# A change to a kernel

A Trainium2 kernel in raw Bass. Each change is traced through the code before it is run; then its result is given, and at the end why.

## The inputs

From the reference program:

~~~python
kernel_name = 'mk_prb_d1_jaxref_r8_14e9fd'
_drawn_inputs = setup_inputs
def setup_inputs(seed: int=0):
    np.random.seed(seed)
    _w = jnp.asarray
    def _L0_attn_setup():
        import jax, jax.numpy as jnp
        import numpy as np
        B, T = (4, 256)
        D_MODEL = 128
        N_HEADS = 8
        HEAD_DIM = 32
        KV_LRANK = 64
        def _orthogonalize_per_head(w):
            chunks = w.reshape(N_HEADS, HEAD_DIM, D_MODEL)
            def ns(m):
                A = m @ m.T
                Bm = 1.5 * jnp.eye(HEAD_DIM, dtype=m.dtype) - 0.5 * A
                return Bm @ m
            return jax.vmap(ns)(chunks).reshape(w.shape)
        key = jax.random.key(seed)
        ks = jax.random.split(key, 6)
        def lin(k, out_dim, in_dim):
            bound = 1.0 / np.sqrt(in_dim)
            return jax.random.uniform(k, (out_dim, in_dim), jnp.float32, -bound, bound)
        Wq = _orthogonalize_per_head(lin(ks[0], N_HEADS * HEAD_DIM, D_MODEL))
        return {'x': jax.random.normal(ks[1], (B, T, D_MODEL), jnp.float32), 'Wq': Wq, 'Wkv_down': lin(ks[2], KV_LRANK, D_MODEL), 'Wk_up': lin(ks[3], N_HEADS * HEAD_DIM, KV_LRANK), 'Wv_up': lin(ks[4], N_HEADS * HEAD_DIM, KV_LRANK), 'Wo': lin(ks[5], D_MODEL, N_HEADS * HEAD_DIM)}
    _L0_attn_in = _L0_attn_setup()
    def _L0_ffn_setup():
        import jax, jax.numpy as jnp
        import numpy as np
        TOP_K = 2
        key = jax.random.key(seed)
        ks = jax.random.split(key, 5)
        B, T, D, F, E = (2, 256, 128, 512, 8)
        x = jax.random.normal(ks[0], (B, T, D), dtype=jnp.float32)
        router_w = jax.random.normal(ks[1], (D, E + 1), dtype=jnp.float32) * 0.02
        router_b = jax.random.normal(ks[2], (E + 1,), dtype=jnp.float32) * 0.02
        w1 = jax.random.normal(ks[3], (E, D, F), dtype=jnp.float32) * 0.02
        w2 = jax.random.normal(ks[4], (E, F, D), dtype=jnp.float32) * 0.02
        return {'x': x, 'router_w': router_w, 'router_b': router_b, 'w1': w1, 'w2': w2}
    _L0_ffn_in = _L0_ffn_setup()
    _d = {'L0_attn_x': _L0_attn_in['x'], 'L0_attn_Wq': _L0_attn_in['Wq'], 'L0_attn_Wkv_down': _L0_attn_in['Wkv_down'], 'L0_attn_Wk_up': _L0_attn_in['Wk_up'], 'L0_attn_Wv_up': _L0_attn_in['Wv_up'], 'L0_attn_Wo': _L0_attn_in['Wo'], 'L0_ffn_router_w': _L0_ffn_in['router_w'], 'L0_ffn_router_b': _L0_ffn_in['router_b'], 'L0_ffn_w1': _L0_ffn_in['w1'], 'L0_ffn_w2': _L0_ffn_in['w2']}
    _x0 = _d['L0_attn_x']
    _d['L0_attn_x'] = jax.random.normal(jax.random.fold_in(jax.random.key(seed), 1), (4, 1024, 128), dtype=_x0.dtype)
    del _x0
    return _d
def setup_inputs(seed=0):
    import zlib
    import numpy as np
    out = dict(_drawn_inputs(seed))
    spreads = {}
    factors = {'L0_attn_Wq': 7.567,
     'L0_attn_Wkv_down': 7.632,
     'L0_attn_Wk_up': 7.562,
     'L0_attn_Wv_up': 6.046,
     'L0_attn_Wo': 6.062,
     'L0_ffn_router_b': 36.296,
     'L0_ffn_w1': 45.68,
     'L0_ffn_w2': 41.517,
     'L0_ffn_router_w': 8.0}
    for name, (base, spread) in spreads.items():
        noise = np.random.default_rng([zlib.crc32(name.encode()), seed]).standard_normal(out[name].shape)
        drawn = base * np.exp(spread * noise) if base else spread * noise
        out[name] = jnp.asarray(drawn.astype(out[name].dtype))
    for name, factor in factors.items():
        out[name] = (out[name] * factor).astype(out[name].dtype)
    return out
~~~

## The kernel

This version passes the check below. Parts that the changes do not touch are left out, as marked.

~~~python
import concourse.bass as bass
from concourse import mybir
from contextlib import ExitStack
B, T, D = 4, 1024, 128
H, HD, R = 8, 32, 64
E, F = 8, 512
N = B * T
W = 512
CH = N // W
TILES = N // 128
G = 4
KC = T // 128
FC = F // 128
E1 = E + 1
EPS = 1e-5
SCALE = HD ** -0.5
fp32 = mybir.dt.float32
f32r = mybir.dt.float32r
ALU = mybir.AluOpType
ACT = mybir.ActivationFunctionType
AX = mybir.AxisListType
MAXES = [("max", u) for u in range(G * 4 * 2)] + [("turn", 0)]
def projections(latent):
    lat = [("latent", j) for j in range(2)] if latent else []
    return lat + [(k, j) for j in range(2) for k in ("q", "k")] + [("v", j) for j in range(2)]
def cut(units, sizes):
    out, at = [], 0
    for s in sizes:
        out.append(units[at:at + s])
        at += s
    assert at == len(units)
    return out
def group_steps(g, last):
    nxt = [] if last and g == 1 else projections(latent=(g == 1))
    maxes = cut(MAXES, [5, 0, 4, 6, 6, 6, 6, 0])
    maxes[1], maxes[2] = nxt[:-2], nxt[-2:] + maxes[2]
    return maxes + ([[]] * 8 if last and g == 1 else cut(MAXES, [5, 5, 5, 5, 5, 5, 3, 0]))
def between(units):
    return [units[len(units) * j // 5:len(units) * (j + 1) // 5] for j in range(5)]
PROLOGUE = projections(latent=True) + MAXES
BATCH = [u for g in range(2) for s in group_steps(g, False) for u in s]
AUX_BATCH = len(BATCH)
assert AUX_BATCH % 2 == 0
TURNS = [n for n, u in enumerate(BATCH) if u[0] == "turn"]
LAST_SPLIT = [PROLOGUE.index(("q", 1))] + [n for n, u in enumerate(BATCH) if u == ("q", 1)]
def build(nc, xn_d, xT_d, wqT_d, wdT_d, wkT_d, wvT_d, woT_d, rw_d, rb_d, w1_d, w2_d, out_d):
    gates_d = nc.dram_tensor("gates_d", (E1 * TILES, 128), fp32, kind="Internal").ap()
    ctx = ExitStack()
    with ctx:
        def sb(name, shape, dt=fp32, at=ctx):
            return at.enter_context(nc.sbuf_tensor(name, shape, dt))
        def sem(name):
            return ctx.enter_context(nc.semaphore(name))
        ident = sb("ident", [128, 128])
        ones = sb("ones", [128, HD])
        xhi = sb("xhi", [D, N], f32r)
        xlo = sb("xlo", [D, N], f32r)
        acc = sb("acc", [D, N])
# ... lines 59 to 66 left out
        wo = sb("wo", [128, 2, D])
# ... lines 68 to 88 left out
        w1_hi = sb("w1_hi", [D, 2, F], f32r, at=early)
        w1_lo = sb("w1_lo", [D, 2, F], f32r, at=early)
# ... lines 91 to 98 left out
        qst = [sb(f"qst{i}", [3 * HD + 1, 2, G, W], f32r) for i in range(2)]
        kst = [sb(f"kst{i}", [3 * HD + 1, G, T], f32r) for i in range(2)]
# ... lines 101 to 106 left out
        P = [sb(f"P{i}", [128, G, W]) for i in range(4)]
# ... lines 108 to 112 left out
        rden = sb("rden", [128, W])
        on = sb("on", [128, W])
        ps = [ctx.enter_context(nc.psum_tensor(f"ps{i}", [128, 2, W], fp32)) for i in range(2)]
        aux = [ctx.enter_context(nc.psum_tensor(f"aux{i}", [128, W], fp32)) for i in range(2)]
        ps_o = ctx.enter_context(nc.psum_tensor("ps_o", [128, W], fp32))
        ps_d = ctx.enter_context(nc.psum_tensor("ps_d", [128, W], fp32))
        x_in = [sem(f"x_in{i}") for i in range(4)]
# ... lines 120 to 129 left out
        xlo_set = sem("xlo_set")
# ... lines 131 to 133 left out
        rec_done = sem("rec_done")
# ... lines 135 to 137 left out
        gates_turned = sem("gates_turned")
        gatesT_set = sem("gatesT_set")
# ... lines 140 to 145 left out
        gelu_done = sem("gelu_done")
        hlo_done = sem("hlo_done")
        down_done = sem("down_done")
        yg_done = sem("yg_done")
# ... lines 150 to 152 left out
        aux_ready = sem("aux_ready")
        aux_free = [sem(f"aux_free{i}") for i in range(2)]
# ... lines 155 to 158 left out
        st_ready = sem("st_ready")
        exp_done = sem("exp_done")
        pv_done = sem("pv_done")
        psum_done = sem("psum_done")
        den_done = sem("den_done")
        o_copied = sem("o_copied")
        on_done = sem("on_done")
        wo_done = sem("wo_done")
        attn_added = sem("attn_added")
        out_done = sem("out_done")
        PAIRS = E // 2
        ITEMS = 2 * CH
        STACK = 16 * 6 * G
        CONSTS = 16 * 10
        def split3(out, w_hi, w_lo, m_hi, m_lo, start, stop):
            nc.tensor.matmul(out, w_hi, m_lo, start=start, stop=False)
            nc.tensor.matmul(out, w_lo, m_hi, start=False, stop=False)
            return nc.tensor.matmul(out, w_hi, m_hi, start=False, stop=stop)
        def sections(eng, batch):
            batch(0, True, False)
            with eng.Fori(1, B - 1) as b:
                batch(b, False, False)
            batch(B - 1, False, True)
        def aux_at(b, local):
            return len(PROLOGUE) + AUX_BATCH * b + local
        def aux_bank(local):
            return (len(PROLOGUE) + local) % 2
        def aux_turn(b, local):
            return (AUX_BATCH // 2) * b + (len(PROLOGUE) + local) // 2
        def wait_unit_read(eng, b, local):
            eng.wait_ge(aux_free[aux_bank(local)], aux_turn(b, local) + 1)
        block = ctx.enter_context(nc.Block())
        @block.sync
        def _(sp):
# ... lines 193 to 213 left out
            def load_weights(e):
                sp.wait_ge(w_split, e)
                sp.dma_start(w1_f[:, :], w1_d[bass.ds(e, 1)].rearrange("e d f -> d (e f)")).then_inc(w_in, 16)
                sp.dma_start(w2_f[:, :, :],
                             w2_d[bass.ds(e, 1)].rearrange("e (c p) d -> p (e c) d", p=128)).then_inc(w_in, 16)
            def pair(p, last):
                for j in range(2):
                    if not (last and j == 1):
                        load_weights(2 * p + j + 1)
                if not last:
                    for j in range(2):
                        sp.wait_ge(yg_done, 2 + ITEMS * p + CH * (j + 1))
                        sp.dma_start(gbc[:, j, :], rows[bass.ds(2 * p + j + 2, 1)].rearrange("e n -> (e n)")
                                     .partition_broadcast(128)).then_inc(gbc_in[j], 16)
# ... lines 228 to 230 left out
            def stack(b, unit, n, par, old):
                for k in range(2):
                    wait_unit_read(sp, b, unit + k)
                if old:
                    sp.wait_ge(st_ready, 32 * n - 32)
                for h in range(G):
                    rows = slice(HD * h, HD * (h + 1))
                    for r, src in enumerate((k_hi, k_lo, k_hi)):
                        sp.dma_start(kst[par][HD * r:HD * (r + 1), h, :].bitcast(fp32),
                                     src[rows, :].bitcast(fp32)).then_inc(stacked[par], 16)
                    for r, src in enumerate((q_hi, q_hi, q_lo)):
                        sp.dma_start(qst[par][HD * r:HD * (r + 1), :, h, :].bitcast(fp32),
                                     src[rows, :].rearrange("p (a w) -> p a w", a=2)
                                     .bitcast(fp32)).then_inc(stacked[par], 16)
            def max_row(b, unit, k):
                wait_unit_read(sp, b, unit)
                par, half = (k % 4) // 2, k % 2
                sp.dma_start(qst[par][3 * HD:3 * HD + 1, half, :, :].rearrange("p h w -> p (h w)").bitcast(fp32),
                             maxT[:, k % 2, :].bitcast(fp32)).then_inc(max_in[k % 2], 16)
            def store(b):
                for half in range(2):
                    sp.wait_ge(attn_added, 4 * b + 3 + half)
                    at = T * b + W * half
                    sp.dma_start(out_d[:, bass.ds(at, W)], acc[:, bass.ds(at, W)]).then_inc(out_done, 16)
            sp.wait_ge(stack_ones, 2)
            stack(0, LAST_SPLIT[0] - len(PROLOGUE), 0, 0, False)
            max_row(0, -1, 0)
            def batch(b, first, last):
                stack(b, LAST_SPLIT[1], 2 * b + 1, 1, not first)
                max_row(b, TURNS[0], 1)
                max_row(b, TURNS[1], 2)
                if not first:
                    store(b - 1)
                if not last:
                    stack(b, LAST_SPLIT[2], 2 * b + 2, 0, True)
                max_row(b, TURNS[2] - (8 if last else 0), 3)
                if not last:
                    max_row(b, TURNS[3], 4)
            sections(sp, batch)
            store(B - 1)
            sp.wait_ge(out_done, 16 * CH)
        @block.gpsimd
        def _(pool):
# ... lines 274 to 282 left out
            def add_gated(m, i):
                pool.wait_ge(yg_done, 3 + m)
                cols = slice(W * i, W * (i + 1))
                nc.gpsimd.tensor_tensor(acc[:, cols], acc[:, cols], yg[:, i % 2, :], ALU.add).then_inc(yg_added, 1)
# ... lines 287 to 312 left out
            def pair_sum(i, k, j):
                J = 4 * i + j
                pool.wait_ge(exp_done, 16 * i + 4 * j + 4)
                if not (k == "first" and j == 0):
                    pool.wait_ge(den_done, J)
                a, c = P[(2 * j) % 4], P[(2 * j + 1) % 4]
                nc.gpsimd.tensor_tensor(Psum[:, :, :], a[:, :, :], c[:, :, :], ALU.add).then_inc(psum_done, 1)
            def batch(b, first, last):
                for k in range(4):
                    for j in range(4):
                        pair_sum(4 * b + k, "first" if first and k == 0 else k, j)
            sections(pool, batch)
        @block.scalar
        def _(act):
# ... lines 327 to 339 left out
            nc.scalar.copy(gatesT[:, :, :],
                           ps_d[0:3 * TILES, 0:384].rearrange("r (a t) -> r a t", a=3)).then_inc(gatesT_set, 1)
            def gelu(p, k):
                m = ITEMS * p + k
                for c in range(FC):
                    u = FC * m + c
                    act.wait_ge(up_done, u + 1)
                    if c == 0:
                        act.wait_ge(down_done, m + 1)
                    act.wait_ge(hlo_done, u + 1)
                    src = ps[c // 2][:, c % 2, :]
                    nc.scalar.activation(h_hi[:, k % 2, c, :], src, ACT.Gelu)
                    nc.scalar.activation(hf[:, c % 2, :], src, ACT.Gelu).then_inc(gelu_done, 1)
# ... lines 353 to 355 left out
            def exps(b, first, last):
                local, proj = 0, 0
                for g in range(2):
                    n = 2 * b + g
                    for s, units in enumerate(group_steps(g, last)):
                        i, c = 2 * n + s // 8, s % 8
                        for hp in range(2):
                            u = 16 * i + 2 * c + hp
                            act.wait_ge(st_ready, u + 1)
                            if not (first and g == 0 and s < 4):
                                act.wait_ge(pv_done, 8 * i + c - 3)
                                act.wait_ge(psum_done, 4 * i + c // 2 - 1)
                            nc.scalar.activation(P[c % 4][:, 2 * hp:2 * hp + 2, :], ps[hp][:, :, :], ACT.Exp,
                                                 scale=SCALE).then_inc(exp_done, 1)
                        if c == 0 and not (first and g == 0 and s == 0):
                            copy_o(i - 1, first and g == 0 and s == 8)
                        for kind, j in units:
                            project(b, g + 1, kind, j, aux_at(b, local), aux_bank(local))
                            local += 1
            def copy_o(i, start):
                act.wait_ge(pv_done, 8 * i + 8)
                if not start:
                    act.wait_ge(on_done, i)
                nc.scalar.copy(oT[:, :], ps_o[:, :]).then_inc(o_copied, 1)
            def project(b, g, kind, j, at, bank):
                cols, par = slice(W * j, W * (j + 1)), g % 2
                if kind not in ("q", "k", "latent", "v"):
                    return
                act.wait_ge(aux_ready, at + 1)
                if kind in ("q", "k"):
                    if j == 0 and b is not None:
                        act.wait_ge(stacked[1 - par], STACK * (b + 1))
                    dst = q_hi if kind == "q" else k_hi
                    nc.scalar.copy(dst[:, cols], aux[bank][:, :]).then_inc(hi_done, 1)
                elif kind == "latent":
                    nc.scalar.copy(lat[:, cols], aux[bank][0:R, :]).then_inc(aux_free[bank], 1)
                else:
                    nc.scalar.copy(v[par][:, 4 * j:4 * j + 4, :],
                                   aux[bank][:, :].rearrange("p (t d) -> p t d", t=4)).then_inc(aux_free[bank], 1)
            act.wait_ge(stack_ones, 2)
            for at, (kind, j) in enumerate(PROLOGUE):
                project(None, 0, kind, j, at, at % 2)
# ... lines 398 to 402 left out
        def _(dve):
            links = [0]
            def link(ins):
                links[0] += 1
                ins.then_inc(chain, 1)
                dve.wait_ge(chain, links[0])
# ... lines 409 to 486 left out
            def pair(p, last):
                for k in range(ITEMS):
                    m = ITEMS * p + k
                    for c in range(FC):
                        dve.wait_ge(gelu_done, 4 + FC * m + c + 1)
                        nc.vector.tensor_tensor(h_lo[:, k % 2, c, :], hf[:, c % 2, :],
                                                h_hi[:, k % 2, c, :].bitcast(fp32), ALU.subtract).then_inc(hlo_done, 1)
                    if k:
                        gate(p, k - 1)
                    if k % CH == 2 and not (last and k > CH):
                        split_weights(2 * p + k // CH + 1, (k // CH + 1) % 2)
                gate(p, ITEMS - 1)
# ... lines 499 to 502 left out
            def unit(b, g, k, kind, j, at, local):
                bank = aux_bank(local)
                if kind in ("max", "turn"):
                    dve.wait_ge(aux_ready, at + 1)
                if kind == "max":
                    nc.vector.reduce_max(halfmax[:, k % 2, j // 2, j % 2:j % 2 + 1], aux[bank][:, :],
                                         AX.X).then_inc(aux_free[bank], 1)
                    if j == 2 * 4 * G - 1:
                        wait_unit_read(dve, b, local - 1)
                        wait_unit_read(dve, b, local)
                        nc.vector.tensor_tensor(qmax[:, k % 2, :], halfmax[:, k % 2, :, 0], halfmax[:, k % 2, :, 1],
                                                ALU.max).then_inc(qmax_done, 1)
                elif kind == "turn":
                    if not (isinstance(b, int) and b == 0 and k < 2):
                        dve.wait_ge(max_in[k % 2], 16 * (2 * b + k // 2))
                    nc.vector.tensor_scalar(maxT[:, k % 2, :], aux[bank][0:G * 4, 0:128], -1.0, None,
                                            ALU.mult).then_inc(aux_free[bank], 1)
                elif kind in ("q", "k"):
                    hi, lo = (q_hi, q_lo) if kind == "q" else (k_hi, k_lo)
                    dve.wait_ge(hi_done, 4 * (2 * b + g) + 2 * j + (1 if kind == "q" else 2))
                    cols = slice(W * j, W * (j + 1))
                    nc.vector.tensor_tensor(lo[:, cols], aux[bank][:, :], hi[:, cols].bitcast(fp32),
                                            ALU.subtract).then_inc(aux_free[bank], 1)
            def normalise(i):
                dve.wait_ge(den_done, 4 * i + 4)
                nc.vector.reciprocal(rden[:, :], ps_d[:, :]).then_inc(rec_done, 1)
                dve.wait_ge(rec_done, i + 1)
                dve.wait_ge(o_copied, i + 1)
                nc.vector.tensor_tensor(on[:, :], oT[:, :], rden[:, :], ALU.mult).then_inc(on_done, 1)
            def add(i, at):
                dve.wait_ge(wo_done, i + 1)
                cols = bass.ds(at, W)
                nc.vector.tensor_tensor(acc[:, cols], acc[:, cols], ps_d[:, :], ALU.add).then_inc(attn_added, 1)
            def batch(b, first, last):
                local = 0
                for g in range(2):
                    n = 2 * b + g
                    for s, units in enumerate(group_steps(g, last)):
                        i, c, kb = 2 * n + s // 8, s % 8, 2 * g + s // 8
                        for kind, j in units:
                            unit(b, g + 1, kb + 1, kind, j, aux_at(b, local), local)
                            local += 1
                        if first and kb == 0:
                            continue
                        if c == 2:
                            normalise(i - 1)
                        if c == 3:
                            at = T * b + W * ((kb - 1) % 2) if kb else T * b - W
                            add(i - 1, at)
            dve.wait_ge(stack_ones, 2)
            for at, (kind, j) in enumerate(PROLOGUE):
                unit(0, 0, 0, kind, j, at, at - len(PROLOGUE))
            sections(dve, batch)
            normalise(4 * B - 1)
            add(4 * B - 1, N - W)
        @block.tensor
        def _(pe):
# ... lines 560 to 575 left out
            for a in range(3):
                last = nc.tensor.transpose(ps_d[0:3 * TILES, 128 * a:128 * a + 128],
# ... lines 578 to 580 left out
            def up(p, k):
                m, i, par = ITEMS * p + k, k % CH, k // CH
                if i == 0:
                    pe.wait_ge(w_split, 2 * p + par + 1)
                cols = slice(W * i, W * (i + 1))
                for c in range(FC):
                    pe.wait_ge(gelu_done, FC * m + c + 1)
                    w = slice(128 * c, 128 * c + 128)
                    split3(ps[c // 2][:, c % 2, :], w1_hi[:, par, w], w1_lo[:, par, w], xhi[:, cols], xlo[:, cols],
                           True, True).then_inc(up_done, 1)
            def down(p, k):
                m, par = ITEMS * p + k, k // CH
                pe.wait_ge(yg_done, m + 1)
                for c in range(FC):
                    pe.wait_ge(hlo_done, 2 + FC * m + c + 1)
                    last = split3(aux[k % 2][:, :], w2_hi[:, par, c, :], w2_lo[:, par, c, :], h_hi[:, k % 2, c, :],
                                  h_lo[:, k % 2, c, :], c == 0, c == FC - 1)
                last.then_inc(down_done, 1)
# ... lines 599 to 604 left out
            def unit(b, g, k, kind, j, local, start):
                out, par, b_of = aux[aux_bank(local)], g % 2, b + g // 2
                if not start:
                    wait_unit_read(pe, b, local - 2)
# ... lines 609 to 618 left out
                elif kind == "turn":
                    pe.wait_ge(qmax_done, 4 * b + k + 1)
                    nc.tensor.transpose(out[0:G * 4, 0:128], qmax[:, k % 2, :], ident[:, :]).then_inc(aux_ready, 1)
                elif kind == "latent":
                    toks = bass.ds(T * b_of + W * j, W)
# ... lines 624 to 639 left out
            def scores(b, i, k, c, hp, start):
                gp, half = k // 2, k % 2
                if not start:
                    pe.wait_ge(exp_done, 16 * i + 2 * c + hp - 1)
                if c == 0 and hp == 0:
                    pe.wait_ge(max_in[k % 2], 16 * (2 * b + k // 2 + 1))
                for x_ in range(2):
                    hh = 2 * hp + x_
                    last = nc.tensor.matmul(ps[hp][:, x_, :], kst[gp][:, hh, 128 * c:128 * c + 128],
                                            qst[gp][:, half, hh, :], start=True, stop=True)
                last.then_inc(st_ready, 1)
            def values(i, k, c, start):
                pe.wait_ge(exp_done, 16 * i + 2 * c + 2)
                gp = k // 2
                if c == 0:
                    if not start:
                        pe.wait_ge(o_copied, i)
                for h in range(G):
                    rows = slice(HD * h, HD * (h + 1))
                    last = nc.tensor.matmul(ps_o[rows, :], v[gp][:, c, rows], P[c % 4][:, h, :], start=(c == 0),
                                            stop=(c == KC - 1), skip_group_check=True)
                last.then_inc(pv_done, 1)
            def denominators(i, j, start):
                pe.wait_ge(psum_done, 4 * i + j + 1)
                if j == 0 and not start:
                    pe.wait_ge(attn_added, i)
                for h in range(G):
                    rows = slice(HD * h, HD * (h + 1))
                    last = nc.tensor.matmul(ps_d[rows, :], ones[:, :], Psum[:, h, :], start=(j == 0), stop=(j == 3),
                                            skip_group_check=True)
                last.then_inc(den_done, 1)
            def output(i, k):
                pe.wait_ge(on_done, i + 1)
                nc.tensor.matmul(ps_d[:, :], wo[:, k // 2, :], on[:, :], start=True, stop=True).then_inc(wo_done, 1)
            def lagging(i, k, c, first):
                k1 = (k - 1) % 4
                if c == 0:
                    if not first:
                        values(i - 1, k1, KC - 1, False)
                else:
                    values(i, k, c - 1, first)
                if c == 3 and not first:
                    output(i - 1, k1)
            def sums(i, k, c, first):
                if c in (4, 6):
                    denominators(i, c // 2 - 2, first)
                if c in (0, 2) and not first:
                    denominators(i - 1, c // 2 + 2, False)
            def batch(b, first, last):
                local = 0
                for g in range(2):
                    n = 2 * b + g
                    for s, units in enumerate(group_steps(g, last)):
                        i, c, k = 2 * n + s // 8, s % 8, 2 * g + s // 8
                        def beside(us):
                            nonlocal local
                            for kind, j in us:
                                unit(b, g + 1, k + 1, kind, j, local, False)
                                local += 1
                        places = between(units)
                        beside(places[0])
                        scores(b, i, k, c, 0, first and s == 0 and g == 0)
                        beside(places[1])
                        scores(b, i, k, c, 1, first and s == 0 and g == 0)
                        beside(places[2])
                        lagging(i, k, c, first and k == 0)
                        beside(places[3])
                        sums(i, k, c, first and k == 0)
                        beside(places[4])
            for at, (kind, j) in enumerate(PROLOGUE):
                if at < 2:
                    pe.wait_ge(yg_done, 2 + E * CH)
                unit(0, 0, 0, kind, j, at - len(PROLOGUE), at < 2)
# ... lines 713 to 717 left out
            output(i, 3)
def kernel(L0_attn_x, L0_attn_Wq, L0_attn_Wkv_down, L0_attn_Wk_up, L0_attn_Wv_up, L0_attn_Wo, L0_ffn_router_w,
# ... lines 720 to 738 left out
    ins = [nc.dram_tensor(k, a.shape, mybir.dt.from_np(a.dtype), kind="ExternalInput").ap()
           for k, a in arrays.items()]
    out = nc.dram_tensor("outT", (D, N), fp32, kind="ExternalOutput").ap()
# ... lines 742 to 745 left out
~~~

## The check

Each version is built for the chip and then run in the instruction-level simulator with its race detector on. The run must end, and the outputs must be finite and agree with the reference within bounds. A version can fail by a data race, a semaphore race, a deadlock, NaN or inf, wrong values, a read of memory that it has not written, or a refusal by the build. The simulator fills memory that was never written with NaN and refuses most reads of bytes that still belong to an earlier tile.

## Change 1, to the kernel above

~~~diff
--- before.py
+++ after.py
@@ -19,6 +19,7 @@
 ALU = mybir.AluOpType
 ACT = mybir.ActivationFunctionType
 AX = mybir.AxisListType
+AB = 3
 MAXES = [("max", u) for u in range(G * 4 * 2)] + [("turn", 0)]
 def projections(latent):
     lat = [("latent", j) for j in range(2)] if latent else []
@@ -32,17 +33,30 @@
     return out
 def group_steps(g, last):
     nxt = [] if last and g == 1 else projections(latent=(g == 1))
-    maxes = cut(MAXES, [5, 0, 4, 6, 6, 6, 6, 0])
-    maxes[1], maxes[2] = nxt[:-2], nxt[-2:] + maxes[2]
-    return maxes + ([[]] * 8 if last and g == 1 else cut(MAXES, [5, 5, 5, 5, 5, 5, 3, 0]))
-def between(units):
-    return [units[len(units) * j // 5:len(units) * (j + 1) // 5] for j in range(5)]
+    one = cut(MAXES, [5, 0, 5, 6, 6, 5, 6, 0])
+    one[1], one[2] = nxt[:-2], nxt[-2:] + one[2]
+    two = [[] for _ in range(8)] if last and g == 1 else cut(MAXES, [4, 4, 5, 5, 5, 5, 5, 0])
+    for steps in (one, two):
+        steps[5] = [("out", 0)] + steps[5]
+    return one + two
 PROLOGUE = projections(latent=True) + MAXES
-BATCH = [u for g in range(2) for s in group_steps(g, False) for u in s]
-AUX_BATCH = len(BATCH)
-assert AUX_BATCH % 2 == 0
-TURNS = [n for n, u in enumerate(BATCH) if u[0] == "turn"]
-LAST_SPLIT = [PROLOGUE.index(("q", 1))] + [n for n, u in enumerate(BATCH) if u == ("q", 1)]
+AUX_BATCH = sum(len(s) for g in range(2) for s in group_steps(g, False))
+assert AUX_BATCH % AB == 0
+def numbered(first, last):
+    at = len(PROLOGUE) - (not first)
+    for g in range(2):
+        for s, units in enumerate(group_steps(g, last)):
+            k, out = 2 * g + s // 8, []
+            for kind, j in units:
+                if not (first and k == 0 and kind == "out"):
+                    out.append((kind, j, at))
+                    at += 1
+            yield g, k, s % 8, out
+LAST_OUT = max(no for _, _, _, us in numbered(False, True) for _, _, no in us) + 1
+def places(units):
+    return [units[len(units) * j // 6:len(units) * (j + 1) // 6] for j in range(6)]
+def find(first, last, kind, j, k):
+    return next(no for _, kk, _, us in numbered(first, last) for t, jj, no in us if (t, jj, kk) == (kind, j, k))
 def build(nc, xn_d, xT_d, wqT_d, wdT_d, wkT_d, wvT_d, woT_d, rw_d, rb_d, w1_d, w2_d, out_d):
     gates_d = nc.dram_tensor("gates_d", (E1 * TILES, 128), fp32, kind="Internal").ap()
     ctx = ExitStack()
@@ -112,10 +126,11 @@
         oT = sb("oT", [128, W])
         rden = sb("rden", [128, W])
         on = sb("on", [128, W])
-        ps = [ctx.enter_context(nc.psum_tensor(f"ps{i}", [128, 2, W], fp32)) for i in range(2)]
-        aux = [ctx.enter_context(nc.psum_tensor(f"aux{i}", [128, W], fp32)) for i in range(2)]
+        st = [ctx.enter_context(nc.psum_tensor(f"st{i}", [128, W], fp32)) for i in range(3)]
+        aux = [ctx.enter_context(nc.psum_tensor(f"aux{i}", [128, W], fp32)) for i in range(AB)]
         ps_o = ctx.enter_context(nc.psum_tensor("ps_o", [128, W], fp32))
         ps_d = ctx.enter_context(nc.psum_tensor("ps_d", [128, W], fp32))
+        up_ps = st + [ps_d]
         x_in = [sem(f"x_in{i}") for i in range(4)]
         res_in = sem("res_in")
         const_in = sem("const_in")
@@ -151,7 +166,7 @@
         same_a = sem("same_a")
         stack_ones = sem("stack_ones")
         aux_ready = sem("aux_ready")
-        aux_free = [sem(f"aux_free{i}") for i in range(2)]
+        aux_free = [sem(f"aux_free{i}") for i in range(AB)]
         hi_done = sem("hi_done")
         qmax_done = sem("qmax_done")
         stacked = [sem(f"stacked{i}") for i in range(2)]
@@ -163,8 +178,6 @@
         den_done = sem("den_done")
         o_copied = sem("o_copied")
         on_done = sem("on_done")
-        wo_done = sem("wo_done")
-        attn_added = sem("attn_added")
         out_done = sem("out_done")
         PAIRS = E // 2
         ITEMS = 2 * CH
@@ -179,14 +192,11 @@
             with eng.Fori(1, B - 1) as b:
                 batch(b, False, False)
             batch(B - 1, False, True)
-        def aux_at(b, local):
-            return len(PROLOGUE) + AUX_BATCH * b + local
-        def aux_bank(local):
-            return (len(PROLOGUE) + local) % 2
-        def aux_turn(b, local):
-            return (AUX_BATCH // 2) * b + (len(PROLOGUE) + local) // 2
-        def wait_unit_read(eng, b, local):
-            eng.wait_ge(aux_free[aux_bank(local)], aux_turn(b, local) + 1)
+        ST = G * KC
+        def units_read(b, no):
+            return AUX_BATCH // AB * b + no // AB + 1
+        def wait_unit_read(eng, b, no):
+            eng.wait_ge(aux_free[no % AB], units_read(b, no))
         block = ctx.enter_context(nc.Block())
         @block.sync
         def _(sp):
@@ -228,11 +238,10 @@
             with sp.Fori(0, PAIRS - 1) as p:
                 pair(p, False)
             pair(PAIRS - 1, True)
-            def stack(b, unit, n, par, old):
-                for k in range(2):
-                    wait_unit_read(sp, b, unit + k)
-                if old:
-                    sp.wait_ge(st_ready, 32 * n - 32)
+            def held(value):
+                return value if isinstance(value, int) else sp.snap(value)
+            def stack(b, no, par):
+                wait_unit_read(sp, b, no)
                 for h in range(G):
                     rows = slice(HD * h, HD * (h + 1))
                     for r, src in enumerate((k_hi, k_lo, k_hi)):
@@ -242,32 +251,35 @@
                         sp.dma_start(qst[par][HD * r:HD * (r + 1), :, h, :].bitcast(fp32),
                                      src[rows, :].rearrange("p (a w) -> p a w", a=2)
                                      .bitcast(fp32)).then_inc(stacked[par], 16)
-            def max_row(b, unit, k):
-                wait_unit_read(sp, b, unit)
+            def max_row(b, no, k):
+                wait_unit_read(sp, b, no)
                 par, half = (k % 4) // 2, k % 2
                 sp.dma_start(qst[par][3 * HD:3 * HD + 1, half, :, :].rearrange("p h w -> p (h w)").bitcast(fp32),
                              maxT[:, k % 2, :].bitcast(fp32)).then_inc(max_in[k % 2], 16)
-            def store(b):
-                for half in range(2):
-                    sp.wait_ge(attn_added, 4 * b + 3 + half)
-                    at = T * b + W * half
-                    sp.dma_start(out_d[:, bass.ds(at, W)], acc[:, bass.ds(at, W)]).then_inc(out_done, 16)
+            def store(b, no, half):
+                at = T * b + W * half if half == 0 or no == LAST_OUT else T * b - W
+                at, count = held(at), held(units_read(b, no))
+                sp.wait_ge(aux_free[no % AB], count)
+                sp.dma_start(out_d[:, bass.ds(at, W)], acc[:, bass.ds(at, W)]).then_inc(out_done, 16)
             sp.wait_ge(stack_ones, 2)
-            stack(0, LAST_SPLIT[0] - len(PROLOGUE), 0, 0, False)
-            max_row(0, -1, 0)
+            stack(0, PROLOGUE.index(("k", 1)), 0)
+            max_row(0, len(PROLOGUE) - 1, 0)
             def batch(b, first, last):
-                stack(b, LAST_SPLIT[1], 2 * b + 1, 1, not first)
-                max_row(b, TURNS[0], 1)
-                max_row(b, TURNS[1], 2)
+                def no(kind, j, k):
+                    return find(first, last, kind, j, k)
+                stack(b, no("k", 1, 0), 1)
+                max_row(b, no("turn", 0, 0), 1)
                 if not first:
-                    store(b - 1)
+                    store(b, no("out", 0, 0), 1)
+                max_row(b, no("turn", 0, 1), 2)
                 if not last:
-                    stack(b, LAST_SPLIT[2], 2 * b + 2, 0, True)
-                max_row(b, TURNS[2] - (8 if last else 0), 3)
+                    stack(b, no("k", 1, 2), 0)
+                max_row(b, no("turn", 0, 2), 3)
+                store(b, no("out", 0, 3), 0)
                 if not last:
-                    max_row(b, TURNS[3], 4)
+                    max_row(b, no("turn", 0, 3), 4)
             sections(sp, batch)
-            store(B - 1)
+            store(B - 1, LAST_OUT, 1)
             sp.wait_ge(out_done, 16 * CH)
         @block.gpsimd
         def _(pool):
@@ -312,7 +324,7 @@
                 nc.gpsimd.memset(kst[i][3 * HD:3 * HD + 1, :, :].bitcast(fp32), 1.0).then_inc(stack_ones, 1)
             def pair_sum(i, k, j):
                 J = 4 * i + j
-                pool.wait_ge(exp_done, 16 * i + 4 * j + 4)
+                pool.wait_ge(exp_done, ST * i + 8 * j + 8)
                 if not (k == "first" and j == 0):
                     pool.wait_ge(den_done, J)
                 a, c = P[(2 * j) % 4], P[(2 * j + 1) % 4]
@@ -347,43 +359,39 @@
                     if c == 0:
                         act.wait_ge(down_done, m + 1)
                     act.wait_ge(hlo_done, u + 1)
-                    src = ps[c // 2][:, c % 2, :]
+                    src = up_ps[c][:, :]
                     nc.scalar.activation(h_hi[:, k % 2, c, :], src, ACT.Gelu)
                     nc.scalar.activation(hf[:, c % 2, :], src, ACT.Gelu).then_inc(gelu_done, 1)
             with act.Fori(0, PAIRS) as p:
                 for k in range(ITEMS):
                     gelu(p, k)
             def exps(b, first, last):
-                local, proj = 0, 0
-                for g in range(2):
-                    n = 2 * b + g
-                    for s, units in enumerate(group_steps(g, last)):
-                        i, c = 2 * n + s // 8, s % 8
-                        for hp in range(2):
-                            u = 16 * i + 2 * c + hp
-                            act.wait_ge(st_ready, u + 1)
-                            if not (first and g == 0 and s < 4):
-                                act.wait_ge(pv_done, 8 * i + c - 3)
-                                act.wait_ge(psum_done, 4 * i + c // 2 - 1)
-                            nc.scalar.activation(P[c % 4][:, 2 * hp:2 * hp + 2, :], ps[hp][:, :, :], ACT.Exp,
-                                                 scale=SCALE).then_inc(exp_done, 1)
-                        if c == 0 and not (first and g == 0 and s == 0):
-                            copy_o(i - 1, first and g == 0 and s == 8)
-                        for kind, j in units:
-                            project(b, g + 1, kind, j, aux_at(b, local), aux_bank(local))
-                            local += 1
+                for g, k, c, units in numbered(first, last):
+                    i, start = 4 * b + k, first and k == 0
+                    for h in range(G):
+                        u = ST * k + G * c + h
+                        act.wait_ge(st_ready, 4 * ST * b + u + 1)
+                        if h == 0 and not (start and c < 4):
+                            act.wait_ge(pv_done, 8 * i + c - 3)
+                            act.wait_ge(psum_done, 4 * i + c // 2 - 1)
+                        nc.scalar.activation(P[c % 4][:, h, :], st[u % 3][:, :], ACT.Exp,
+                                             scale=SCALE).then_inc(exp_done, 1)
+                    if c == 0 and not start:
+                        copy_o(i - 1, first and k == 1)
+                    for kind, j, no in units:
+                        project(b, g + 1, kind, j, no)
             def copy_o(i, start):
                 act.wait_ge(pv_done, 8 * i + 8)
                 if not start:
                     act.wait_ge(on_done, i)
                 nc.scalar.copy(oT[:, :], ps_o[:, :]).then_inc(o_copied, 1)
-            def project(b, g, kind, j, at, bank):
-                cols, par = slice(W * j, W * (j + 1)), g % 2
+            def project(b, g, kind, j, no):
+                cols, par, bank = slice(W * j, W * (j + 1)), g % 2, no % AB
                 if kind not in ("q", "k", "latent", "v"):
                     return
-                act.wait_ge(aux_ready, at + 1)
+                act.wait_ge(aux_ready, AUX_BATCH * b + no + 1)
                 if kind in ("q", "k"):
-                    if j == 0 and b is not None:
+                    if j == 0 and g:
                         act.wait_ge(stacked[1 - par], STACK * (b + 1))
                     dst = q_hi if kind == "q" else k_hi
                     nc.scalar.copy(dst[:, cols], aux[bank][:, :]).then_inc(hi_done, 1)
@@ -394,7 +402,7 @@
                                    aux[bank][:, :].rearrange("p (t d) -> p t d", t=4)).then_inc(aux_free[bank], 1)
             act.wait_ge(stack_ones, 2)
             for at, (kind, j) in enumerate(PROLOGUE):
-                project(None, 0, kind, j, at, at % 2)
+                project(0, 0, kind, j, at)
             sections(act, exps)
             act.wait_ge(pv_done, 8 * 4 * B)
             act.wait_ge(on_done, 4 * B - 1)
@@ -500,16 +508,16 @@
             with dve.Fori(0, PAIRS - 1) as p:
                 pair(p, False)
             pair(PAIRS - 1, True)
-            def unit(b, g, k, kind, j, at, local):
-                bank = aux_bank(local)
-                if kind in ("max", "turn"):
-                    dve.wait_ge(aux_ready, at + 1)
+            def unit(b, g, k, kind, j, no):
+                bank = no % AB
+                if kind in ("max", "turn", "out"):
+                    dve.wait_ge(aux_ready, AUX_BATCH * b + no + 1)
                 if kind == "max":
                     nc.vector.reduce_max(halfmax[:, k % 2, j // 2, j % 2:j % 2 + 1], aux[bank][:, :],
                                          AX.X).then_inc(aux_free[bank], 1)
                     if j == 2 * 4 * G - 1:
-                        wait_unit_read(dve, b, local - 1)
-                        wait_unit_read(dve, b, local)
+                        wait_unit_read(dve, b, no - 1)
+                        wait_unit_read(dve, b, no)
                         nc.vector.tensor_tensor(qmax[:, k % 2, :], halfmax[:, k % 2, :, 0], halfmax[:, k % 2, :, 1],
                                                 ALU.max).then_inc(qmax_done, 1)
                 elif kind == "turn":
@@ -523,38 +531,43 @@
                     cols = slice(W * j, W * (j + 1))
                     nc.vector.tensor_tensor(lo[:, cols], aux[bank][:, :], hi[:, cols].bitcast(fp32),
                                             ALU.subtract).then_inc(aux_free[bank], 1)
+                elif kind == "out":
+                    add(b, k - 2, bank)
+            def invert(i, q):
+                if q == 0:
+                    dve.wait_ge(den_done, 4 * i + 4)
+                cols = slice(128 * q, 128 * q + 128)
+                ins = nc.vector.reciprocal(rden[:, cols], ps_d[:, cols])
+                if q == 3:
+                    ins.then_inc(rec_done, 1)
             def normalise(i):
-                dve.wait_ge(den_done, 4 * i + 4)
-                nc.vector.reciprocal(rden[:, :], ps_d[:, :]).then_inc(rec_done, 1)
                 dve.wait_ge(rec_done, i + 1)
                 dve.wait_ge(o_copied, i + 1)
                 nc.vector.tensor_tensor(on[:, :], oT[:, :], rden[:, :], ALU.mult).then_inc(on_done, 1)
-            def add(i, at):
-                dve.wait_ge(wo_done, i + 1)
-                cols = bass.ds(at, W)
-                nc.vector.tensor_tensor(acc[:, cols], acc[:, cols], ps_d[:, :], ALU.add).then_inc(attn_added, 1)
+            def add(b, k, bank):
+                cols = bass.ds(T * b + W * (k % 2), W) if k >= 0 else bass.ds(T * b - W, W)
+                nc.vector.tensor_tensor(acc[:, cols], acc[:, cols], aux[bank][:, :],
+                                        ALU.add).then_inc(aux_free[bank], 1)
             def batch(b, first, last):
-                local = 0
-                for g in range(2):
-                    n = 2 * b + g
-                    for s, units in enumerate(group_steps(g, last)):
-                        i, c, kb = 2 * n + s // 8, s % 8, 2 * g + s // 8
-                        for kind, j in units:
-                            unit(b, g + 1, kb + 1, kind, j, aux_at(b, local), local)
-                            local += 1
-                        if first and kb == 0:
-                            continue
-                        if c == 2:
-                            normalise(i - 1)
-                        if c == 3:
-                            at = T * b + W * ((kb - 1) % 2) if kb else T * b - W
-                            add(i - 1, at)
+                for g, k, c, units in numbered(first, last):
+                    i, start = 4 * b + k, first and k == 0
+                    for q, (kind, j, no) in enumerate(units):
+                        unit(b, g + 1, k + 1, kind, j, no)
+                        if c == 3 and not start and q < 4:
+                            invert(i - 1, q)
+                    if c == 3 and not start:
+                        for q in range(len(units), 4):
+                            invert(i - 1, q)
+                        normalise(i - 1)
             dve.wait_ge(stack_ones, 2)
             for at, (kind, j) in enumerate(PROLOGUE):
-                unit(0, 0, 0, kind, j, at, at - len(PROLOGUE))
+                unit(0, 0, 0, kind, j, at)
             sections(dve, batch)
-            normalise(4 * B - 1)
-            add(4 * B - 1, N - W)
+            i = 4 * B - 1
+            for q in range(4):
+                invert(i, q)
+            normalise(i)
+            unit(B - 1, 2, 5, "out", 0, LAST_OUT)
         @block.tensor
         def _(pe):
             pe.sem_inc(down_done, 2)
@@ -586,7 +599,7 @@
                 for c in range(FC):
                     pe.wait_ge(gelu_done, FC * m + c + 1)
                     w = slice(128 * c, 128 * c + 128)
-                    split3(ps[c // 2][:, c % 2, :], w1_hi[:, par, w], w1_lo[:, par, w], xhi[:, cols], xlo[:, cols],
+                    split3(up_ps[c][:, :], w1_hi[:, par, w], w1_lo[:, par, w], xhi[:, cols], xlo[:, cols],
                            True, True).then_inc(up_done, 1)
             def down(p, k):
                 m, par = ITEMS * p + k, k // CH
@@ -602,10 +615,10 @@
                     if k:
                         down(p, k - 1)
                 down(p, ITEMS - 1)
-            def unit(b, g, k, kind, j, local, start):
-                out, par, b_of = aux[aux_bank(local)], g % 2, b + g // 2
-                if not start:
-                    wait_unit_read(pe, b, local - 2)
+            def unit(b, g, k, kind, j, no):
+                out, par, b_of = aux[no % AB], g % 2, b + g // 2
+                if not (g == 0 and no < AB):
+                    wait_unit_read(pe, b, no - AB)
                 cols = slice(W * j, W * (j + 1))
                 if kind == "max":
                     hh, qt, kh = j // 8, (j // 2) % 4, j % 2
@@ -619,6 +632,10 @@
                 elif kind == "turn":
                     pe.wait_ge(qmax_done, 4 * b + k + 1)
                     nc.tensor.transpose(out[0:G * 4, 0:128], qmax[:, k % 2, :], ident[:, :]).then_inc(aux_ready, 1)
+                elif kind == "out":
+                    pe.wait_ge(on_done, 4 * b + k - 1)
+                    nc.tensor.matmul(out[:, :], wo[:, ((k - 2) % 4) // 2, :], on[:, :], start=True,
+                                     stop=True).then_inc(aux_ready, 1)
                 elif kind == "latent":
                     toks = bass.ds(T * b_of + W * j, W)
                     split3(out[0:R, :], wd_hi[:, :], wd_lo[:, :], xhi[:, toks], xlo[:, toks], True,
@@ -637,19 +654,16 @@
                         last = nc.tensor.matmul(out[:, 128 * q:128 * q + 128], lat[:, 128 * t:128 * t + 128],
                                                 wv[:, 128 * par:128 * par + 128], start=True, stop=True)
                     last.then_inc(aux_ready, 1)
-            def scores(b, i, k, c, hp, start):
-                gp, half = k // 2, k % 2
-                if not start:
-                    pe.wait_ge(exp_done, 16 * i + 2 * c + hp - 1)
-                if c == 0 and hp == 0:
+            def scores(b, k, c, h, first):
+                gp, half, u = k // 2, k % 2, ST * k + G * c + h
+                if not (first and u < 3):
+                    pe.wait_ge(exp_done, 4 * ST * b + {0: -2, 1: -1, 2: -3}.get(u, u - 3) + 1)
+                if c == 0 and h == 0:
                     pe.wait_ge(max_in[k % 2], 16 * (2 * b + k // 2 + 1))
-                for x_ in range(2):
-                    hh = 2 * hp + x_
-                    last = nc.tensor.matmul(ps[hp][:, x_, :], kst[gp][:, hh, 128 * c:128 * c + 128],
-                                            qst[gp][:, half, hh, :], start=True, stop=True)
-                last.then_inc(st_ready, 1)
+                nc.tensor.matmul(st[u % 3][:, :], kst[gp][:, h, 128 * c:128 * c + 128], qst[gp][:, half, h, :],
+                                 start=True, stop=True).then_inc(st_ready, 1)
             def values(i, k, c, start):
-                pe.wait_ge(exp_done, 16 * i + 2 * c + 2)
+                pe.wait_ge(exp_done, ST * i + G * c + G)
                 gp = k // 2
                 if c == 0:
                     if not start:
@@ -662,15 +676,12 @@
             def denominators(i, j, start):
                 pe.wait_ge(psum_done, 4 * i + j + 1)
                 if j == 0 and not start:
-                    pe.wait_ge(attn_added, i)
+                    pe.wait_ge(rec_done, i)
                 for h in range(G):
                     rows = slice(HD * h, HD * (h + 1))
                     last = nc.tensor.matmul(ps_d[rows, :], ones[:, :], Psum[:, h, :], start=(j == 0), stop=(j == 3),
                                             skip_group_check=True)
                 last.then_inc(den_done, 1)
-            def output(i, k):
-                pe.wait_ge(on_done, i + 1)
-                nc.tensor.matmul(ps_d[:, :], wo[:, k // 2, :], on[:, :], start=True, stop=True).then_inc(wo_done, 1)
             def lagging(i, k, c, first):
                 k1 = (k - 1) % 4
                 if c == 0:
@@ -678,44 +689,32 @@
                         values(i - 1, k1, KC - 1, False)
                 else:
                     values(i, k, c - 1, first)
-                if c == 3 and not first:
-                    output(i - 1, k1)
             def sums(i, k, c, first):
                 if c in (4, 6):
                     denominators(i, c // 2 - 2, first)
                 if c in (0, 2) and not first:
                     denominators(i - 1, c // 2 + 2, False)
             def batch(b, first, last):
-                local = 0
-                for g in range(2):
-                    n = 2 * b + g
-                    for s, units in enumerate(group_steps(g, last)):
-                        i, c, k = 2 * n + s // 8, s % 8, 2 * g + s // 8
-                        def beside(us):
-                            nonlocal local
-                            for kind, j in us:
-                                unit(b, g + 1, k + 1, kind, j, local, False)
-                                local += 1
-                        places = between(units)
-                        beside(places[0])
-                        scores(b, i, k, c, 0, first and s == 0 and g == 0)
-                        beside(places[1])
-                        scores(b, i, k, c, 1, first and s == 0 and g == 0)
-                        beside(places[2])
-                        lagging(i, k, c, first and k == 0)
-                        beside(places[3])
-                        sums(i, k, c, first and k == 0)
-                        beside(places[4])
+                for g, k, c, units in numbered(first, last):
+                    i, start = 4 * b + k, first and k == 0
+                    for place, us in enumerate(places(units)):
+                        for kind, j, no in us:
+                            unit(b, g + 1, k + 1, kind, j, no)
+                        if place < G:
+                            scores(b, k, c, place, first)
+                        elif place == G:
+                            lagging(i, k, c, start)
+                        else:
+                            sums(i, k, c, start)
+            pe.wait_ge(yg_done, 2 + E * CH)
             for at, (kind, j) in enumerate(PROLOGUE):
-                if at < 2:
-                    pe.wait_ge(yg_done, 2 + E * CH)
-                unit(0, 0, 0, kind, j, at - len(PROLOGUE), at < 2)
+                unit(0, 0, 0, kind, j, at)
             sections(pe, batch)
             i = 4 * B - 1
             values(i, 3, KC - 1, False)
             denominators(i, 2, False)
             denominators(i, 3, False)
-            output(i, 3)
+            unit(B - 1, 2, 5, "out", 0, LAST_OUT)
 def kernel(L0_attn_x, L0_attn_Wq, L0_attn_Wkv_down, L0_attn_Wk_up, L0_attn_Wv_up, L0_attn_Wo, L0_ffn_router_w,
            L0_ffn_router_b, L0_ffn_w1, L0_ffn_w2):
     import numpy as np
~~~

### Trace

1. The diff, in order.
 - `AB = 3`; `group_steps` recuts the maxima and puts `("out", 0)` at the head of step 5 of each half.
 - `numbered`, `places` and `find` replace the local counters and `between`; there are six places.
 - PSUM: `ps` (2 x 2 banks) becomes `st` (3 banks); `aux` grows to 3; `up_ps = st + [ps_d]`.
 - `wo_done` and `attn_added` are removed; `aux_free` has 3 entries.
 - sync: `stack`, `max_row` and `store` wait on `aux_free`.
 - gpsimd: `pair_sum` counts `exp_done` by head.
 - scalar: gelu reads `up_ps[c]`; exps run per head from `st[u % 3]`, then `project`.
 - vector: `invert` in quarters, `normalise` at step 3, `add` reads an aux bank.
 - tensor: `up` writes `up_ps[c]`; an "out" unit; per-head `scores`; `denominators` waits `rec_done`; six places per step.

2. Counts. `PROLOGUE` is 8 + 33 = 41. The cuts 5+0+5+6+6+5+6+0 and 4+4+5+5+5+5+5+0 are both 33. Group 0 has 6+33+1+33+1 = 74 units and group 1 has 8+33+1+33+1 = 76, so `AUX_BATCH` = 150, divisible by 3. The first batch starts at 41 and drops one "out", ending at 189. Batch 1 starts at 150 + 40 = 190. Numbering is continuous, and `50*b + no//3 + 1` is the right count for each bank.

3. PSUM space: 3 `st` + 3 `aux` + `ps_o` + `ps_d` is 8 banks of 2 KiB, exactly the capacity the Trainium skill's PSUM page gives. Each matmul writes one bank of 512 fp32. The build has room.

4. Do the per-head score banks wait on the right reader? `u` restarts at each batch with 128 scores. The previous batch's 126, 127 and 125 sit in banks 0, 1 and 2, which are relative -2, -1 and -3. The table `{0: -2, 1: -1, 2: -3}.get(u, u - 3)` names exactly those. A middle `u` = 70 waits for 67, in the same bank 1. This closes.

5. Is `ps_d` safe as the fourth `up` bank? At m=0, c=3 the wait is `gelu_done` >= 4, and `dve.wait_ge(gelu_done, 4 + ...)` implies an initial credit of 4. The scalar engine also reads `ps_d` in the `gatesT` copy, which increments only `gatesT_set`. No printed tensor wait names `gatesT_set`. Ordering could still come through `w_split` or an omitted line; those lines are left out, so this stays a possible race, not an established one. Later items are held by `gelu_done` of the previous item.

6. Does the output path lose an order with `wo_done` and `attn_added`? The "out" matmul waits `on_done >= 4*b + k - 1`, with k already one higher than the step's index: on the step of index kb this is `4*b + kb`, the tile before. The DVE `add` waits `aux_ready` for that unit, and the store waits for its `aux_free`. `denominators` waits `rec_done`, since only the reciprocal now reads `ps_d`. The four quarters of `invert` are in one DVE queue, which the PSUM page calls strict FIFO; the increment on the last quarter stands for all four on that basis. `on` is rewritten after the next `rec_done`, whose denominators j=2,3 are issued at the next tile's steps 0 and 2, after the earlier "out" matmul in tensor order. This holds as far as the printed waits show.

7. Now the tensor order against the scalar order inside a step. In the tensor `batch`:
 `for place, us in enumerate(places(units))` first issues the units of the place, then `if place < G: scores(b, k, c, place, first)`. So units of places 0 to 3 stand in front of score h = 0 to 3.
 In `exps` the scalar engine runs all four heads, each after `act.wait_ge(st_ready, 4 * ST * b + u + 1)`, and only afterwards `for kind, j, no in units: project(...)`.
 The question is whether a unit in place 1, 2 or 3 can wait on a projection of its own step.

8. Group 0, step 1: `nxt[:-2]` is q0, k0, q1, k1. The cuts 4*j//6 are 0,0,1,2,2,3,4, so q0 is in place 1, k0 in place 2, q1 in place 4, k1 in place 5. Only k1 reaches back three units to q0, and by place 5 all four scores are issued. The scalar engine can finish its exps and copy q0. No cycle here.

9. Group 1, step 1, batch 0 (not last): `projections(latent=True)` has eight units, and `nxt[:-2]` has six: latent0, latent1, q0, k0, q1, k1. The cuts are 0,1,2,3,4,5,6, one unit per place. Tensor order is latent0, score 0, latent1, score 1, q0, score 2, k0, score 3, q1, `lagging`, k1, `sums`.
 Numbers: group 0 of the first batch has 39 + 34 = 73 units, so group 1 starts at 114. Step 0 has five maxima, 114 to 118. Then latent0 = 119, latent1 = 120, q0 = 121, k0 = 122.

10. k0 calls `wait_unit_read(pe, b, no - AB)` with no - 3 = 119, which is latent0. That is `aux_free[2] >= 119//3 + 1 = 40`. The 40th increment on bank 2 comes only from the scalar branch `nc.scalar.copy(lat[:, cols], aux[bank][0:R, :]).then_inc(aux_free[bank], 1)`.
 That copy is issued after exp h=3 of step c=1, k=2: u = 32*2 + 4*1 + 3 = 71, waiting for `st_ready >= 72`. The 72nd `st_ready` is score h=3, which sits behind k0 in the tensor queue.
 So the tensor engine waits on the scalar engine's latent0 copy, and the scalar engine waits on a score queued behind that wait.

11. Could another increment break the cycle? Bank 2's next unit after 119 is 122, k0 itself, so no other increment can supply the 40th. The semaphore wait blocks the in-order instruction stream; the tensor engine's reorder described by the Trainium skill's TensorE page pulls weight loads ahead only, while matmuls stay in program order. The exps for h=0 to 2 complete without helping, since `project` follows the whole head loop.
 The unmodified code used five places and two score calls: with six units, places 0 and 1 hold one unit each before the second score, so q0 onward came after both scores. Splitting scores over four places is what moves k0 in front of one.

12. The remaining places, briefly. The last batch has no projections in group 1, so its step 1 holds nothing; the failure is met in batch 0 already. The sync engine's `held` snaps register expressions; the start of `store` does not affect this cycle.

13. Ranking. The cycle of steps 9 to 11 depends only on program order and printed waits, so it is certain on every schedule in batch 0. The `ps_d` question of step 5 would be met earlier in the run, but it rests on omitted lines and is only possible. The forecast is a deadlock between tensor unit 122 and scalar exp 71.

Verdict before the run: it deadlocks (chance of passing: 3 in 100).

### Result

The version failed with a data race.

~~~text
PsumBankConflict: PSUM bank conflict (core 0): PE WRITE(ps_d) and the earlier Activation READ(ps_d) both use PSUM bank 7, partitions 0-31, and nothing orders them: the earlier instruction is Activation instruction #19 and engine PE is only synchronized with Activation instructions through #18.
Prior Instruction I-829 : ACT TensorCopy wait:S[gates_turned]>=1 out=[dt.float32@gatesT_set:[[384, 96], [1, 384]]] in=[dt.float32@ps_d_set:[[512, 96], [1, 384]]]  update:S[gatesT_set]++1
Current Instruction I-5180 :  PE Matmult wait:S[gelu_done]>=R[PE_tmp_5177] out=[dt.float32@ps_d_set:[[512, 128], [1, 512]]] in=[dt.float32r@xlo_set:[[4096, 128], [1, 512]], dt.float32r@w1_hi_set+384:[[1024, 128], [1, 128]]] start_tensor_calc=True stop_tensor_calc=False tile_size=(128, 128) tile_position=(0, 0) 
~~~

## Trying a fix

Step 5's possible race is real: I-5180 is `up` at c=3 writing `ps_d`; I-829, ACT #19, is the `gatesT` copy, and PE has ACT only through #18. PE must wait on `gatesT_set`. Steps 9 to 11's deadlock remains behind it, so scores move ahead of each place's units.

~~~diff
--- before.py
+++ after.py
@@ -592,4 +592,5 @@
             last.then_inc(gates_turned, 1)
             pe.wait_ge(xlo_set, CH)
+            pe.wait_ge(gatesT_set, 1)
             def up(p, k):
                 m, i, par = ITEMS * p + k, k % CH, k // CH
@@ -699,11 +700,11 @@
                     i, start = 4 * b + k, first and k == 0
                     for place, us in enumerate(places(units)):
+                        if place < G:
+                            scores(b, k, c, place, first)
                         for kind, j, no in us:
                             unit(b, g + 1, k + 1, kind, j, no)
-                        if place < G:
-                            scores(b, k, c, place, first)
-                        elif place == G:
+                        if place == G:
                             lagging(i, k, c, start)
-                        else:
+                        elif place > G:
                             sums(i, k, c, start)
             pe.wait_ge(yg_done, 2 + E * CH)
~~~

The copy's own increment orders its read before every `up` write. The likely producer of `gates_turned` precedes `up`, so no cycle is expected. Scores first also clears an earlier deadlock: in group 0, step 2, max 53 waited for v0, unit 50, in front of score 3. Now at most three units precede score 3, none waiting on another's read. PSUM space is unchanged. The left-out lines and further faults in the attention phase remain the risk. Chance of passing: 77 in 100.

The patched version passed the check.

The pass confirms that `pe.wait_ge(gatesT_set, 1)` orders the copy before `up`; the patched version was not run on a chip. The wait also holds c = 0 to 2 of the first `up`, which do not write `ps_d`; the race needs it only in front of c = 3. Units of places 0 to 3 now follow that place's score; no run tested that hunk alone. The patch's context prints that producer: `last.then_inc(gates_turned, 1)` stands in front of the added wait. The scalar lines in front of the copy are left out; that none of them waits on something behind the new wait rests on the pass.

## Why change 1 failed

The deciding rule, from the message and the Trainium skill's PSUM page: two engines on one bank and quadrant need an order. A wait met by initial credits gives none. The old `up` used `ps` only; `ps_d` was next written by `denominators`, behind `psum_done` and `exp_done`. On a chip an overlap raises `PSUM_COLLISION` and spoils data, and an early write would spoil the gates.

The trace in hindsight. Step 5 found the pair and then left it: "this stays a possible race, not an established one". Step 13 ranked it below the cycle. The diff gave `up` a new bank, the printed copy reads that bank, the first wait is met by credits, and no hunk adds a wait that orders the two. The race deserved first place; it also comes earlier in the run.

The deadlock of steps 9 to 11 recounts correctly, but no run shows it, and it is not even the first cycle. No step visited group 0, step 2, in batch 0, whose seven units are v0 = 50, v1 = 51 and maxima 52 to 56. Unit 53 falls in place 3 and waits for unit 50, which the scalar engine copies only after exp 11. Step 13's forecast of unit 122 against exp 71 is therefore false apart from the race too: the tensor engine would stop at unit 53 and never reach unit 122. The patched version has neither cycle: in places 0 to 3 it issues the score before the units.

To carry over. When a change gives a loop a PSUM bank that another engine used in an earlier phase, check that the loop's first access to it is ordered after that use, directly or through other waits; a wait that initial credits already meet does not give that order. When work moves between per-head scores, check every step's units against the other engine's order.
